# A change to a kernel

A Trainium2 kernel in raw Bass. Each change is traced through the code before it is run; then its result is given, and at the end why.

## The inputs

From the reference program:

~~~python
kernel_name = 'mk_adaln_d1_jaxref_r8_79fd5a'
_drawn_inputs = setup_inputs
def setup_inputs(seed: int=0):
    np.random.seed(seed)
    _w = jnp.asarray
    def _L0_attn_setup():
        import jax, jax.numpy as jnp
        import numpy as np
        B, S, E = (2, 256, 128)
        H, W_SIZE = (16, 128)
        D = E // H
        key = jax.random.key(seed)
        ks = jax.random.split(key, 7)
        std = 1.0 / np.sqrt(E)
        return {'x': jax.random.normal(ks[0], (B, S, E), dtype=jnp.float32), 'Wq': jax.random.normal(ks[1], (E, E), dtype=jnp.float32) * std, 'bq': jax.random.normal(ks[2], (E,), dtype=jnp.float32) * std, 'Wk': jax.random.normal(ks[3], (E, E), dtype=jnp.float32) * std, 'bk': jax.random.normal(ks[4], (E,), dtype=jnp.float32) * std, 'Wv': jax.random.normal(ks[5], (E, E), dtype=jnp.float32) * std, 'bv': jax.random.normal(ks[6], (E,), dtype=jnp.float32) * std}
    _L0_attn_in = _L0_attn_setup()
    def _L0_ffn_setup():
        import jax, jax.numpy as jnp
        import numpy as np
        D_MODEL = 128
        N_EXPERTS = 8
        TOP_K = 2
        FFN_HIDDEN = 4 * D_MODEL
        key = jax.random.key(seed)
        ks = jax.random.split(key, 6)
        def xavier(k, shape):
            fan_in, fan_out = (shape[-2], shape[-1])
            lim = jnp.sqrt(6.0 / (fan_in + fan_out))
            return jax.random.uniform(k, shape, jnp.float32, -lim, lim)
        x = jax.random.normal(ks[0], (4, 256, D_MODEL), jnp.float32)
        w_gate = xavier(ks[1], (N_EXPERTS, D_MODEL))
        W1 = xavier(ks[2], (N_EXPERTS, D_MODEL, FFN_HIDDEN))
        b1 = jnp.zeros((N_EXPERTS, FFN_HIDDEN), jnp.float32)
        W2 = xavier(ks[3], (N_EXPERTS, FFN_HIDDEN, D_MODEL))
        b2 = jnp.zeros((N_EXPERTS, D_MODEL), jnp.float32)
        return {'x': x, 'w_gate': w_gate, 'W1': W1, 'b1': b1, 'W2': W2, 'b2': b2}
    _L0_ffn_in = _L0_ffn_setup()
    _L0_c = _w((lambda *s: np.random.randn(*s).astype(np.float32) * 0.05)(32, 128))
    _L0_wmod = _w((lambda *s: np.random.randn(*s).astype(np.float32) * 0.05)(128, 6 * 128) * 128 ** (-0.5))
    _d = {'L0_attn_x': _L0_attn_in['x'], 'L0_attn_Wq': _L0_attn_in['Wq'], 'L0_attn_bq': _L0_attn_in['bq'], 'L0_attn_Wk': _L0_attn_in['Wk'], 'L0_attn_bk': _L0_attn_in['bk'], 'L0_attn_Wv': _L0_attn_in['Wv'], 'L0_attn_bv': _L0_attn_in['bv'], 'L0_ffn_w_gate': _L0_ffn_in['w_gate'], 'L0_ffn_W1': _L0_ffn_in['W1'], 'L0_ffn_b1': _L0_ffn_in['b1'], 'L0_ffn_W2': _L0_ffn_in['W2'], 'L0_ffn_b2': _L0_ffn_in['b2'], 'L0_c': _L0_c, 'L0_wmod': _L0_wmod}
    _x0 = _d['L0_attn_x']
    _d['L0_attn_x'] = jax.random.normal(jax.random.fold_in(jax.random.key(seed), 1), (32, 256, 128), dtype=_x0.dtype)
    del _x0
    return _d
def setup_inputs(seed=0):
    import zlib
    import numpy as np
    out = dict(_drawn_inputs(seed))
    spreads = {'L0_ffn_b1': (0.0, 0.764), 'L0_ffn_b2': (0.0, 0.611)}
    factors = {'L0_attn_bq': 8.0, 'L0_attn_bk': 8.0, 'L0_attn_bv': 8.0}
    for name, (base, spread) in spreads.items():
        noise = np.random.default_rng([zlib.crc32(name.encode()), seed]).standard_normal(out[name].shape)
        drawn = base * np.exp(spread * noise) if base else spread * noise
        out[name] = jnp.asarray(drawn.astype(out[name].dtype))
    for name, factor in factors.items():
        out[name] = (out[name] * factor).astype(out[name].dtype)
    return out
~~~

## The kernel

This version passes the check below. Parts that the changes do not touch are left out, as marked.

~~~python
from contextlib import ExitStack
import concourse.bass as bass
from concourse import mybir
P = 128
F32 = mybir.dt.float32
F32R = mybir.dt.float32r
BF16 = mybir.dt.bfloat16
I32 = mybir.dt.int32
ALU = mybir.AluOpType
ACT = mybir.ActivationFunctionType
AX_X = mybir.AxisListType.X
NB, S, E = 32, 256, 128
H, D = 16, 8
TOK = NB * S
WINDOW = 128
NBLK = S // WINDOW
HG = 4
GB = H // HG
CB = 2
CG = CB * GB
CT = CB * S
NT = CT // P
CHUNKS = NB // CB
GROUPS = CHUNKS * CG
R = S // H
C = S // R
CQ = C // 4
BODY = 2 * CG
BODIES = GROUPS // BODY
LAG = 15
SLOT = 32
SHIFT = 3 * D
NV = D + 1
EPS = 1e-5
MASKED = -1.0e30
U32 = mybir.dt.uint32
NE, TOPK = 8, 2
HID = 512
HC = HID // P
EXP = 2 * HID + HC + E
ROW = E + 2
TR = 256
REGION = TOK
STEPS = -(-(TOPK * TOK + NE * (TR - 1)) // (4 * TR)) * 4
SU = 4
TAB_STEPS = 20
POOL_SETUP = 31
FIN = 4
DVE_BIAS, DVE_SILU, DVE_WEIGHTS, DVE_MOD = 9, 21, 31, 51
def after(eng, sem, count):
    if not isinstance(count, int) or count > 0:
        eng.wait_ge(sem, count)
def live(i, n):
    return not isinstance(i, int) or 0 <= i < n
# ... lines 55 to 64 left out
NEWTON = 3
RSTD_STEPS = 3 + 3 * NEWTON
# ... lines 67 to 90 left out
def build(nc, x, wq, bq, wk, bk, wv, bv, w_gate, w1, b1, w2, b2, cond, wmod, out):
    with ExitStack() as ctx:
        def sb(name, shape, dt=F32):
            return ctx.enter_context(nc.sbuf_tensor(name, shape, dt))
        def passing(scope, name, shape, dt=F32):
            return scope.enter_context(nc.sbuf_tensor(name, shape, dt))
        def psum(name):
            return ctx.enter_context(nc.psum_tensor(name, [P, 512], F32))
        def sem(name):
            return ctx.enter_context(nc.semaphore(name))
        def dram(name, shape):
            return nc.dram_tensor(name, shape, F32, kind="Internal").ap()
        mod_rows = dram("mod_rows", [NB, 6, E])
# ... lines 104 to 110 left out
        pP = [psum("pPa"), psum("pPb")]
        pB = psum("pB")
        ident = sb("ident", [P, P])
# ... lines 114 to 117 left out
        row_id = sb("row_id", [P, 1], I32)
        row_bits = sb("row_bits", [P, 1], I32)
        low_mask = sb("low_mask", [P, 2])
        quad = sb("quad", [P, 1])
        bias_ind = sb("bias_ind", [P, 4, P], BF16)
        w_slot = sb("w_slot", [P, 2, C, SLOT])
        wvT = sb("wvT", [P, E])
        experts = sb("experts", [P, NE, EXP])
        bias_rep = experts[0:1, :, :].rearrange("o x n -> o (x n)")[:, 0:24 * 256].bitcast(BF16).rearrange(
            "o (r m) -> o r m", m=512)
        bias_lhs = sb("bias_lhs", [P, 2, CQ, P], BF16)
        bv_all = sb("bv_all", [P, E])
        scaleT = sb("scaleT", [P, 2, NB])
        shiftT = sb("shiftT", [P, 2, NB])
# ... lines 132 to 144 left out
        nshiftT = sb("nshiftT", [HG * NBLK, 2, P], F32R)
        with ExitStack() as setup:
            w_nat = passing(setup, "w_nat", [P, 3, E])
            bias_row = passing(setup, "bias_row", [1, 2, E])
            bias_rest = passing(setup, "bias_rest", [1, 2, E])
            bias_part = passing(setup, "bias_part", [1, 3, 2, E], BF16)
            c_in = passing(setup, "c_in", [P, E])
            c_exp = passing(setup, "c_exp", [P, E])
            siluT = passing(setup, "siluT", [P, NB])
# ... lines 154 to 181 left out
        wgT = sb("wgT", [P, NE])
# ... lines 183 to 236 left out
        s_ld = sem("s_ld")
        s_pool0 = sem("s_pool0")
        s_dve0 = sem("s_dve0")
        s_act0 = sem("s_act0")
        s_pe0 = sem("s_pe0")
        s_biasl = sem("s_biasl")
        s_mod = sem("s_mod")
        s_x = [sem("s_x0"), sem("s_x1")]
        s_stats = sem("s_stats")
# ... lines 246 to 254 left out
        s_q = sem("s_q")
        s_k = sem("s_k")
        s_v = sem("s_v")
        s_vst = sem("s_vst")
        s_vr = sem("s_vr")
# ... lines 260 to 285 left out
        s_ldx = sem("s_ldx")
# ... lines 287 to 332 left out
        s_fb = sem("s_fb")
        s_fc = sem("s_fc")
        s_fs = sem("s_fs")
        NLD = 8
        def hid_bank(r, c):
            bank = (pS1, pS2)[r][c // 2]
            return bank[:, (c % 2) * TR:(c % 2 + 1) * TR]
        def apart(eng, sem, count):
            if not isinstance(count, int):
                count = eng.to_reg(count)
                eng.wait_ge(s_ld, 16 * NLD)
            after(eng, sem, count)
        block = ctx.enter_context(nc.Block())
# ... lines 346 to 348 left out
        def rows_of(ap, i, n=1):
            return ap[bass.ds(i, n)]
        @block.sync
        def _(sp):
            for n, w in enumerate((wq, wk, wv)):
                sp.dma_start(w_nat[:, n, :], w).then_inc(s_ld, 16)
            for n, b in enumerate((bq, bk)):
                sp.dma_start(bias_row[0:1, n, :], b.rearrange("(o e) -> o e", o=1)).then_inc(s_ld, 16)
            sp.dma_start(bv_all[:, :], bv.rearrange("(o e) -> o e", o=1).to_broadcast([P, E])).then_inc(s_ld, 16)
            sp.wait_ge(s_pool0, 1)
            sp.dma_start(c_in[0:NB, :], cond).then_inc(s_ld, 16)
            sp.dma_start(wmod_sb[:, :, :], wmod.rearrange("k (m e) -> k m e", m=6)).then_inc(s_ld, 16)
            def load_x_at(t, par):
                apart(sp, s_xn, NT * (t - 1))
                sp.dma_start(x_in[:, par, :, :].rearrange("p (b k) e -> p b k e", b=CB),
                             rows_of(x_tok, CB * t, CB).rearrange("b p k e -> p b k e")).then_inc(s_x[par], 16)
            load_x_at(0, 0)
            load_x_at(1, 1)
            sp.wait_ge(s_pool0, 2)
            sp.wait_ge(s_dve0, DVE_BIAS)
            sp.dma_start(bias_lhs[0:12, :, :, :].rearrange("r n c m -> r n (c m)"),
                         bias_rep.rearrange("o (r n) m -> o r n m", n=2)).then_inc(s_biasl, 16)
            sp.wait_ge(s_biasl, 16)
            sp.dma_start(experts[:, :, 0:HID], w1.rearrange("x p n -> p x n")).then_inc(s_ldx, 16)
            for e in range(NE):
                sp.dma_start(experts[:, e, HID + HC:2 * HID + HC].rearrange("p (c d) -> p c d", c=HC),
                             w2[e].rearrange("(c p) d -> p c d", p=P)).then_inc(s_ldx, 16)
            sp.dma_start(experts[:, :, 2 * HID + HC:EXP],
                         b2.rearrange("(o x) d -> o x d", o=1).broadcast_to([P, NE, E])).then_inc(s_ldx, 16)
            sp.dma_start(b1_rows[:, :], b1.rearrange("x (c p) -> (x c) p", p=P)).then_inc(s_ldx, 16)
            sp.dma_start(wg_rows[:, :], w_gate).then_inc(s_ldx, 16)
            sp.wait_ge(s_dve0, DVE_MOD)
            sp.dma_start(mod_rows, mod_sb[:, :, :]).then_inc(s_mod, 16)
            sp.wait_ge(s_mod, 16)
            def store_v(u):
                apart(sp, s_v, u + 1)
                sp.dma_start(rows_of(v_rows, u).rearrange("o (a p) e -> p (o a) e", p=P),
                             v_tok[:, :, :]).then_inc(s_vst, 16)
# ... lines 387 to 395 left out
            def spread_q(u, par):
                apart(sp, s_q, CQ * (u + 1))
                apart(sp, s_s2, CG * HG * (u - 1))
                for h in range(HG):
                    rows = slice(SLOT * h, SLOT * h + SLOT)
                    sp.dma_start(q_diag[rows, par, :, h, :].bitcast(F32),
                                 q_pack[rows, :, :].bitcast(F32)).then_inc(s_qb, 16)
            store_v(0)
            load_v(0, 0)
            sp.wait_ge(s_pool0, 3)
            spread_q(0, 0)
            sp.wait_ge(s_pool0, POOL_SETUP)
            for e in range(NE):
                sp.dma_start(x_expert[e * REGION:e * REGION + TR].rearrange("(a p) w -> p a w", p=P),
                             pad_rows[:, :, :]).then_inc(s_pad, 16)
            def slot(it, g):
                G, T, s = BODY * it + g, 2 * it + g // CG, g % CG
                par = (g // CG) % 2
                if s == 2 and live(T + 2, CHUNKS):
                    load_x_at(T + 2, par)
                if live(G - 1, GROUPS):
                    apart(sp, s_tmcp, G)
                    gp = (g - 1) % BODY
                    for h in range(HG):
                        row = SLOT * h + SHIFT
                        sp.dma_start(
                            q_diag[row:row + 1, gp // CG, gp % CG, h, :].bitcast(F32).rearrange("o (k i) -> o k i", k=NBLK),
                            nshiftT[NBLK * h:NBLK * h + NBLK, (g - 1) % 2, :].bitcast(F32)).then_inc(s_m[(g - 1) % 2], 16)
                if s == 1 and live(T + 1, CHUNKS) and live(T, CHUNKS):
                    store_v(T + 1)
                if s == 4 and live(T + 1, CHUNKS) and live(T, CHUNKS):
                    load_v(T + 1, 1 - par)
                if s == 5 and live(T + 1, CHUNKS) and live(T, CHUNKS):
                    spread_q(T + 1, 1 - par)
                if g % GB == 2 and live(GB * it + g // GB - 2, NB):
                    B = GB * it + g // GB - 2
                    apart(sp, s_h2, B)
                    sp.dma_start(cs_all[:, :, :], rows_of(mod_rows, B)[:, 3:5, :].broadcast_to([P, 2, E])).then_inc(s_cs, 16)
                if g % GB == 1:
                    B = GB * it + g // GB
                    if live(B, NB):
                        apart(sp, s_fin, B - 1)
                        sp.dma_start(x_res[:, B_par(g), :, :],
                                     rows_of(x_tok, B).rearrange("b p k e -> p (b k) e")).then_inc(s_xr[B_par(g)], 16)
                        sp.dma_start(ga_all[:, B_par(g), :],
                                     rows_of(mod_rows, B)[:, 2, :].to_broadcast([P, E])).then_inc(s_xr[B_par(g)], 16)
                    if live(B - 2, NB):
                        apart(sp, s_fin, B - 1)
                        sp.dma_start(rows_of(x_mid_tok, B - 2).rearrange("b p k e -> p (b k) e"),
                                     x_new[:, B_par(g), :, :]).then_inc(s_st[B_par(g)], 16)
# ... lines 446 to 489 left out
        @block.gpsimd
        def _(pool):
            pool.memset(c_in[:, :], 0.0).then_inc(s_pool0, 1)
            pool.memset(bias_lhs[:, :, :, :], 0.0).then_inc(s_pool0, 1)
            pool.memset(q_diag[:, :, :, :, :].bitcast(F32).rearrange("p a g h i -> p (a g h i)"), 0.0).then_inc(s_pool0, 1)
            pool.memset(ident[:, :], 0.0).then_inc(s_pool0, 1)
            pool.memset(tri[:, :, :], 1.0).then_inc(s_pool0, 1)
            pool.memset(neg[:, :, :], 0.0).then_inc(s_pool0, 1)
            pool.memset(nfloor[:, :], 0.0).then_inc(s_pool0, 1)
            pool.memset(v_slot[:, :, :, :, :, :].rearrange("p a k g h d -> p (a k g h d)"), 0.0).then_inc(s_pool0, 1)
            pool.iota(row_id[:, :], pattern=[[0, 1]], base=0, channel_multiplier=1).then_inc(s_pool0, 1)
            pool.wait_ge(s_pool0, 9)
            pool.memset(v_slot[:, :, :, :, :, D:D + 1].rearrange("p a k g h d -> p (a k g h) d"), 1.0).then_inc(s_pool0, 1)
            pool.affine_select(out=ident[:, :], in_=ident[:, :], compare_op=ALU.not_equal, fill=1.0, base=0,
                               pattern=[[-1, P]], channel_multiplier=1).then_inc(s_pool0, 1)
            pool.affine_select(out=tri[:, 0, :], in_=tri[:, 0, :], compare_op=ALU.is_ge, fill=0.0, base=0,
                               pattern=[[-1, P]], channel_multiplier=1).then_inc(s_pool0, 1)
            pool.affine_select(out=tri[:, 1, :], in_=tri[:, 1, :], compare_op=ALU.is_ge, fill=0.0, base=-1,
                               pattern=[[1, P]], channel_multiplier=-1).then_inc(s_pool0, 1)
            pool.affine_select(out=neg[:, 0, :], in_=neg[:, 0, :], compare_op=ALU.is_gt, fill=MASKED, base=0,
                               pattern=[[-1, P]], channel_multiplier=1).then_inc(s_pool0, 1)
            pool.affine_select(out=neg[:, 1, :], in_=neg[:, 1, :], compare_op=ALU.is_ge, fill=MASKED, base=0,
                               pattern=[[1, P]], channel_multiplier=-1).then_inc(s_pool0, 1)
            pool.affine_select(out=nfloor[:, 1:2], in_=nfloor[:, 1:2], compare_op=ALU.not_equal, fill=-MASKED, base=0,
                               pattern=[[0, 1]], channel_multiplier=1).then_inc(s_pool0, 1)
# ... lines 515 to 532 left out
            def slot(it, g):
# ... lines 534 to 555 left out
                if g % GB == 3 and live(GB * it + g // GB - 1, NB):
                    B = GB * it + g // GB - 1
# ... lines 558 to 583 left out
                if g % GB == 0 and live(GB * it + g // GB - 2, NB):
                    B = GB * it + g // GB - 2
# ... lines 586 to 612 left out
        def _(dve):
            dve0 = [0]
            def step(ins):
                dve0[0] += 1
                ins.then_inc(s_dve0, 1)
                dve.wait_ge(s_dve0, dve0[0])
            dve.wait_ge(s_ld, 16 * NLD)
            step(dve.memset(bias_rep, 0.0))
            step(dve.tensor_scalar(bias_row[:, 0, :], bias_row[:, 0, :], float(D) ** -0.5, None, ALU.mult))
            step(dve.tensor_copy(bias_part[:, 0, :, :], bias_row[:, :, :]))
            step(dve.tensor_tensor(bias_rest[:, :, :], bias_row[:, :, :], bias_part[:, 0, :, :], ALU.subtract))
            step(dve.tensor_copy(bias_part[:, 1, :, :], bias_rest[:, :, :]))
            step(dve.tensor_tensor(bias_rest[:, :, :], bias_rest[:, :, :], bias_part[:, 1, :, :], ALU.subtract))
            step(dve.tensor_copy(bias_part[:, 2, :, :], bias_rest[:, :, :]))
            for a in range(3):
                for c in range(4):
                    for n in range(2):
                        for part in range(3):
                            for cq in range(CQ):
                                src = bias_part[:, a, n, (4 * cq + c) * D:(4 * cq + c + 1) * D]
                                dst = bias_rep[:, (a * 4 + c) * 2 + n, cq * P:(cq + 1) * P].rearrange("o (h m) -> o h m", h=HG)
                                last = dve.tensor_copy(dst[:, :, part * D:(part + 1) * D],
                                                       src.unsqueeze(1).broadcast_to([1, HG, D]))
            step(last)
            step(dve.memset(bias_rep.rearrange("o (r n) m -> o r n m", n=2)[:, 0:4, 1, :].rearrange(
                "o c (g m) -> o c g m", m=SLOT)[:, :, :, SHIFT:SHIFT + 1], 1.0))
            assert dve0[0] == DVE_BIAS
            dve.wait_ge(s_pool0, 9)
            step(dve.tensor_scalar(row_bits[:, :], row_id[:, :], 24, None, ALU.bitwise_and))
            step(dve.tensor_scalar(low_mask[:, 0:1], row_bits[:, :], 16.0, -1.0, ALU.is_equal, ALU.mult))
            step(dve.tensor_scalar(low_mask[:, 1:2], row_bits[:, :], 8.0, -1.0, ALU.is_equal, ALU.mult))
            step(dve.tensor_scalar(row_bits[:, :], row_id[:, :], 3, None, ALU.bitwise_and))
            step(dve.tensor_copy(quad[:, :], row_bits[:, :]))
            for c in range(4):
                step(dve.tensor_scalar(bias_ind[:, c, :], quad[:, 0:1].broadcast_to([P, P]), float(c), None, ALU.is_equal))
            dve.wait_ge(s_act0, 1)
            step(dve.tensor_scalar(c_exp[:, :], c_exp[:, :], 1.0, None, ALU.add))
            step(dve.reciprocal(c_exp[:, :], c_exp[:, :]))
            step(dve.tensor_tensor(c_in[:, :], c_in[:, :], c_exp[:, :], ALU.mult))
            assert dve0[0] == DVE_SILU
            dve.wait_ge(s_pe0, 1)
            for n in range(2):
                view = pP[0][:, n * P:(n + 1) * P].rearrange("p (c d) -> p c d", d=D)
                scale = float(D) ** -0.5 if n == 0 else 1.0
                step(dve.memset(w_slot[:, n, :, SHIFT:SLOT], 0.0))
                for part in range(3):
                    step(dve.tensor_scalar(w_slot[:, n, :, part * D:(part + 1) * D], view, scale, None, ALU.mult))
            step(dve.tensor_copy(wvT[:, :], pP[0][:, 2 * P:3 * P]))
            step(dve.tensor_copy(siluT[:, :], pP[0][:, 3 * P:3 * P + NB]))
            assert dve0[0] == DVE_WEIGHTS
            dve.wait_ge(s_pe0, 2)
            for half in range(2):
                step(dve.tensor_copy(mod_sb[:, 3 * half:3 * half + 3, :].rearrange("b m e -> b (m e)"),
                                     pP[half][0:NB, 0:3 * E]))
            for half in range(2):
                scale_m, gate_m = 3 * half + 1, 3 * half + 2
                step(dve.tensor_scalar(mod_sb[:, scale_m, :], mod_sb[:, scale_m, :], 1.0, None, ALU.add))
                step(dve.tensor_scalar(gate_sign[:, half, :], mod_sb[:, gate_m, :], 0.0, 2.0, ALU.is_ge, ALU.mult))
                step(dve.tensor_scalar(gate_sign[:, half, :], gate_sign[:, half, :], -1.0, None, ALU.add))
                step(dve.tensor_tensor(mod_sb[:, gate_m, :], mod_sb[:, gate_m, :], gate_sign[:, half, :], ALU.mult))
                step(dve.tensor_scalar(mod_sb[:, gate_m, :], mod_sb[:, gate_m, :], 0.25, None, ALU.max))
                step(dve.tensor_tensor(mod_sb[:, gate_m, :], mod_sb[:, gate_m, :], gate_sign[:, half, :], ALU.mult))
            for half in range(2):
                step(dve.tensor_copy(shiftT[:, half, :], pB[:, (2 * half) * NB:(2 * half + 1) * NB]))
                step(dve.tensor_scalar(scaleT[:, half, :], pB[:, (2 * half + 1) * NB:(2 * half + 2) * NB], 1.0, None, ALU.add))
            dve.wait_ge(s_pe0, 3)
            step(dve.tensor_copy(experts[:, :, HID:HID + HC], pP[0][:, 0:NE * HC].rearrange("p (x c) -> p x c", c=HC)))
            step(dve.tensor_copy(wgT[:, :], pP[0][:, NE * HC:NE * HC + NE]))
            assert dve0[0] == DVE_MOD
            def layer_stats(t, par, n):
                dve.wait_ge(s_x[par], 16 * (n + 1))
                after(dve, s_aggr, NT * t)
                for a in range(NT):
                    dve.bn_stats(stats[:, a, :], x_in[:, par, a, :]).then_inc(s_stats, 1)
# ... lines 687 to 701 left out
            def layer_terms(t, par, n):
                layer_stats(t, par, n)
                layer_mean(t)
                layer_guess(t)
                for k in range(NEWTON):
                    layer_newton(t, k)
                layer_offset(t)
            def values(u):
                dve.wait_ge(s_pB, (CQ + 1) * u + 1)
                after(dve, s_vst, 16 * u)
                dve.tensor_tensor(v_tok[:, :, :], pP[1][:, :].rearrange("p (a e) -> p a e", a=NT),
                                  bv_all[:, :].unsqueeze(1).broadcast_to([P, NT, E]), ALU.add).then_inc(s_v, 1)
            def pack(u, n, i, par):
                if n == 0:
                    dve.wait_ge(s_rq, CQ * u + i + 1)
                    if i == 0:
                        after(dve, s_qb, 16 * HG * u)
                    dst = q_pack[:, :, :]
                else:
                    dve.wait_ge(s_rk, CQ * u + i + 1)
                    if i == 0:
                        after(dve, s_s2, CG * HG * (u - 1))
                    dst = k_pack[:, par, :, :]
                dst = dst.rearrange("p g i -> p (g i)").rearrange("p (n c) -> p c n", c=C)[:, 4 * i:4 * i + 4, :]
                dve.scalar_tensor_tensor(out=dst, in0=rounded[:, n, :, :].bitcast(F32), scalar=low_mask[:, n:n + 1],
                                         in1=pP[n][:, :].rearrange("p (c n) -> p c n", c=4),
                                         op0=ALU.mult, op1=ALU.add).then_inc(s_q if n == 0 else s_k, 1)
# ... lines 729 to 795 left out
            def gates(B, b):
                dve.wait_ge(s_ginv, B + 1)
                dve.tensor_tensor(h2_rows[:, b, :, :, E + 1].rearrange("p e k -> p k e"), top_exp[:, :, 0:TOPK],
                                  gate_inv[:, :].unsqueeze(2).broadcast_to([P, NBLK, TOPK]), ALU.mult).then_inc(s_gate, 1)
            dve.wait_ge(s_pool0, POOL_SETUP)
            layer_terms(0, 0, 0)
            values(0)
            for i in range(CQ):
                pack(0, 0, i, 0)
                pack(0, 1, i, 0)
            layer_terms(1, 1, 0)
            def slot(it, g):
                G, T, s = BODY * it + g, 2 * it + g // CG, g % CG
                par = (g // CG) % 2
                prep = live(T + 1, CHUNKS) and live(T, CHUNKS)
                def maxima(h):
                    dve.wait_ge(s_s1, HG * G + h + 1)
                    dve.tensor_reduce(row_max[:, g % 2, h, :], pS1[h % 2][:, :].rearrange("p (k j) -> p k j", k=NBLK),
                                      AX_X, ALU.max).then_inc(s_red, 1)
                B, j = GB * it + g // GB, g % GB
                b = (g // GB) % 2
# ... lines 817 to 922 left out
            assert tab[0] == TAB_STEPS
            dve.wait_ge(s_pv, GROUPS)
            dve.wait_ge(s_mk, NB)
            dve.wait_ge(s_ldx, 16 * (NE + 4))
            def weights(st, r):
                e = dve.value_load(table[0:1, 1, bass.ds(st, 1)], min_val=0, max_val=NE - 1)
                after(dve, s_y, st - SU + 1)
                after(dve, s_ysum, st - SU + 1)
                dve.tensor_copy(w_ring[:, r, :], experts[:, bass.ds(e, 1), :].rearrange("p o n -> p (o n)")).then_inc(s_w, 1)
            def turned(st, r, x):
                dve.wait_ge(s_xt, st + 1)
                dve.tensor_copy(xsT[:, r, :], pB[:, 0:TR]).then_inc(s_xtc, 1)
                after(dve, s_ysc, 16 * NBLK * (st - SU + 1))
                dve.tensor_copy(dest[:, x, :], xs[:, x, :, E]).then_inc(s_dest, 1)
# ... lines 937 to 967 left out
        def _(act):
            act.wait_ge(s_ld, 16 * NLD)
            act.activation(c_exp[:, :], c_in[:, :], ACT.Exp, scale=-1.0).then_inc(s_act0, 1)
            def modulate(u):
                act.wait_ge(s_pA, (CQ + 1) * u + 1)
                after(act, s_pB, (CQ + 1) * u)
                for b in range(CB):
                    act.activation(hT[:, b * S:(b + 1) * S], pP[0][:, b * S:(b + 1) * S], ACT.Identity,
                                   scale=scaleT[:, 0, bass.ds(CB * u + b, 1)],
                                   bias=shiftT[:, 0, bass.ds(CB * u + b, 1)]).then_inc(s_hT, 1)
            def round_piece(u, n, i):
                act.wait_ge(s_pB if n else s_pA, (CQ + 1) * u + 2 + i)
                act.activation(rounded[:, n, :, :].rearrange("p c n -> p (c n)"), pP[n][:, :],
                               ACT.Copy).then_inc(s_rk if n else s_rq, 1)
            def normalise(t, par):
                act.wait_ge(s_off, t + 1)
                after(act, s_pA, (CQ + 1) * (t - 1) + 1)
                for a in range(NT):
                    act.activation(xn[:, a, :], x_in[:, par, a, :], ACT.Identity, scale=rstd[:, a:a + 1],
                                   bias=mean_off[:, a:a + 1]).then_inc(s_xn, 1)
            normalise(0, 0)
            act.wait_ge(s_dve0, DVE_MOD)
            modulate(0)
            for i in range(CQ):
                round_piece(0, 0, i)
                round_piece(0, 1, i)
            normalise(1, 1)
            def slot(it, g):
                G, T, s = BODY * it + g, 2 * it + g // CG, g % CG
                par = (g // CG) % 2
# ... lines 998 to 1061 left out
            def expert_step(it, u):
# ... lines 1063 to 1071 left out
                if live(st - 1, STEPS):
# ... lines 1073 to 1075 left out
                    for k in range(NBLK):
                        act.activation(y_out[:, q, k, :], y_sum[:, q, k, :], ACT.Copy,
                                       scale=xs[:, (u - 1) % SU, k, E + 1:E + 2]).then_inc(s_yout, 1)
            over_steps(act, expert_step)
        @block.tensor
        def _(pe):
            pe.wait_ge(s_pool0, 17)
            pe.wait_ge(s_dve0, DVE_SILU)
            for n in range(3):
                pe.transpose(pP[0][:, n * P:(n + 1) * P], w_nat[:, n, :], ident[:, :])
            pe.transpose(pP[0][:, 3 * P:4 * P], c_in[:, :], ident[:, :]).then_inc(s_pe0, 1)
            pe.wait_ge(s_dve0, DVE_WEIGHTS)
            for half in range(2):
                pe.matmul(pP[half][0:NB, 0:3 * E], siluT[:, :], wmod_sb[:, 3 * half:3 * half + 3, :].rearrange("k m e -> k (m e)"),
                          start=True, stop=True)
            for half in range(2):
                for m in range(2):
                    last = pe.matmul(pB[:, (2 * half + m) * NB:(2 * half + m + 1) * NB], wmod_sb[:, 3 * half + m, :],
                                     siluT[:, :], start=True, stop=True)
            last.then_inc(s_pe0, 1)
            pe.wait_ge(s_dve0, DVE_MOD - 2)
            pe.wait_ge(s_ldx, 16 * (NE + 4))
            pe.transpose(pP[0][:, 0:NE * HC], b1_rows[:, :], ident[0:NE * HC, 0:NE * HC])
            pe.transpose(pP[0][:, NE * HC:NE * HC + NE], wg_rows[:, :], ident[0:NE, 0:NE]).then_inc(s_pe0, 1)
            pe.wait_ge(s_dve0, DVE_MOD)
            def tokens(u):
                pe.wait_ge(s_xn, NT * (u + 1))
                after(pe, s_q, CQ * u)
                for a in range(NT):
                    last = pe.transpose(pP[0][:, a * P:(a + 1) * P], xn[:, a, :], ident[:, :])
                last.then_inc(s_pA, 1)
            def values(u):
                pe.wait_ge(s_hT, CB * (u + 1))
                after(pe, s_k, CQ * u)
                for a in range(NT):
                    last = pe.matmul(pP[1][:, a * P:(a + 1) * P], hT[:, a * P:(a + 1) * P], wvT[:, :], start=True, stop=True)
                last.then_inc(s_pB, 1)
            def project(u, n, i):
                if n == 0:
                    pe.wait_ge(s_hT, CB * (u + 1))
                    after(pe, s_q, CQ * u + i)
                else:
                    pe.wait_ge(s_v, u + 1)
                    after(pe, s_k, CQ * u + i)
                pe.matmul(pP[n][:, :], bias_lhs[:, n, i, :], bias_ind[:, :, :].rearrange("p c n -> p (c n)"),
                          start=True, stop=False, skip_group_check=True)
                heads = hT[:, :].rearrange("p (g h r) -> p h g r", h=HG, r=R)
                for c in range(4):
                    for h in range(HG):
                        last = pe.matmul(pP[n][SLOT * h:SLOT * h + SLOT, c * P:(c + 1) * P].rearrange("p (g r) -> p g r", r=R),
                                         w_slot[:, n, 4 * i + c, :], heads[:, h], start=False, stop=(c == 3),
                                         skip_group_check=True)
                last.then_inc(s_pB if n else s_pA, 1)
            tokens(0)
            values(0)
            for i in range(CQ):
                project(0, 0, i)
                project(0, 1, i)
            def slot(it, g):
                G, T, s = BODY * it + g, 2 * it + g // CG, g % CG
                B, j = GB * it + g // GB, g % GB
                par = (g // CG) % 2
# ... lines 1138 to 1289 left out
_INS = ["L0_attn_x", "L0_attn_Wq", "L0_attn_bq", "L0_attn_Wk", "L0_attn_bk", "L0_attn_Wv", "L0_attn_bv",
        "L0_ffn_w_gate", "L0_ffn_W1", "L0_ffn_b1", "L0_ffn_W2", "L0_ffn_b2", "L0_c", "L0_wmod"]
_OUTS = [((NB, S, E), "float32")]
def kernel(**inputs):
# ... lines 1294 to 1299 left out
    for name in _INS:
        a = _np.ascontiguousarray(inputs[name])
        arrays[f"in_{name}_dram"] = a
        args.append(nc.dram_tensor(f"in_{name}_dram", a.shape, _mybir.dt.from_np(a.dtype), kind="ExternalInput").ap())
    for i, (shape, dtype) in enumerate(_OUTS):
        dt = _mybir.dt.from_np(_np.dtype(dtype))
        args.append(nc.dram_tensor(f"out_{i}_dram", shape, dt, kind="ExternalOutput").ap())
# ... lines 1307 to 1310 left out
~~~

## The check

Each version is built for the chip and then run in the instruction-level simulator with its race detector on. The run must end, and the outputs must be finite and agree with the reference within bounds. A version can fail by a data race, a semaphore race, a deadlock, NaN or inf, wrong values, a read of memory that it has not written, or a refusal by the build. The simulator fills memory that was never written with NaN and refuses most reads of bytes that still belong to an earlier tile. The race detector takes semaphore waits and drains, with what follows from them, as order. Queue order serves between TensorE's matmuls and transposes, except in the row-tile case below; on another engine it does not order a compute instruction's write after an earlier compute instruction's read, whatever the distance. It also counts as data races, when nothing orders them, two engines on one PSUM bank and 32-partition quadrant, reads included; two matmuls from different row tiles of one tiling mode into one bank and quadrant; and two Pool instructions in which different Q7 cores both read or both write the same 16 partitions, the cores being counted from each operand's start partition. A wait on an engine's compute instruction covers its earlier compute instructions. Most reads of SBUF or PSUM bytes last written under another tensor's name are refused, padding included.

## Change 1, to the kernel above

~~~diff
--- before.py
+++ after.py
@@ -46,7 +46,7 @@
 TAB_STEPS = 20
 POOL_SETUP = 31
 FIN = 4
-DVE_BIAS, DVE_SILU, DVE_WEIGHTS, DVE_MOD = 9, 21, 31, 51
+DVE_SILU, DVE_WEIGHTS, DVE_MOD, DVE_COLUMNS, DVE_BIAS, DVE_ROWS, DVE_LATE = 3, 13, 15, 19, 48, 54, 56
 def after(eng, sem, count):
     if not isinstance(count, int) or count > 0:
         eng.wait_ge(sem, count)
@@ -123,8 +123,6 @@
         w_slot = sb("w_slot", [P, 2, C, SLOT])
         wvT = sb("wvT", [P, E])
         experts = sb("experts", [P, NE, EXP])
-        bias_rep = experts[0:1, :, :].rearrange("o x n -> o (x n)")[:, 0:24 * 256].bitcast(BF16).rearrange(
-            "o (r m) -> o r m", m=512)
         bias_lhs = sb("bias_lhs", [P, 2, CQ, P], BF16)
         bv_all = sb("bv_all", [P, E])
         scaleT = sb("scaleT", [P, 2, NB])
@@ -145,9 +143,12 @@
         nshiftT = sb("nshiftT", [HG * NBLK, 2, P], F32R)
         with ExitStack() as setup:
             w_nat = passing(setup, "w_nat", [P, 3, E])
-            bias_row = passing(setup, "bias_row", [1, 2, E])
-            bias_rest = passing(setup, "bias_rest", [1, 2, E])
-            bias_part = passing(setup, "bias_part", [1, 3, 2, E], BF16)
+            bias_row = passing(setup, "bias_row", [3 * 4, 2, CQ, D])
+            bias_rest = passing(setup, "bias_rest", [3 * 4, 2, CQ, D])
+            bias_part = passing(setup, "bias_part", [3 * 4, 3, 2, CQ, D], BF16)
+            bias_mine = passing(setup, "bias_mine", [3 * 4, 3, 2, CQ, D], BF16)
+            part_row = passing(setup, "part_row", [P, 3])
+            bias_bits = passing(setup, "bias_bits", [P, 1], I32)
             c_in = passing(setup, "c_in", [P, E])
             c_exp = passing(setup, "c_exp", [P, E])
             siluT = passing(setup, "siluT", [P, NB])
@@ -239,7 +240,8 @@
         s_dve0 = sem("s_dve0")
         s_act0 = sem("s_act0")
         s_pe0 = sem("s_pe0")
-        s_biasl = sem("s_biasl")
+        s_late = sem("s_late")
+        s_bias = sem("s_bias")
         s_mod = sem("s_mod")
         s_x = [sem("s_x0"), sem("s_x1")]
         s_stats = sem("s_stats")
@@ -333,7 +335,7 @@
         s_fb = sem("s_fb")
         s_fc = sem("s_fc")
         s_fs = sem("s_fs")
-        NLD = 8
+        NLD = 6
         def hid_bank(r, c):
             bank = (pS1, pS2)[r][c // 2]
             return bank[:, (c % 2) * TR:(c % 2 + 1) * TR]
@@ -352,8 +354,6 @@
         def _(sp):
             for n, w in enumerate((wq, wk, wv)):
                 sp.dma_start(w_nat[:, n, :], w).then_inc(s_ld, 16)
-            for n, b in enumerate((bq, bk)):
-                sp.dma_start(bias_row[0:1, n, :], b.rearrange("(o e) -> o e", o=1)).then_inc(s_ld, 16)
             sp.dma_start(bv_all[:, :], bv.rearrange("(o e) -> o e", o=1).to_broadcast([P, E])).then_inc(s_ld, 16)
             sp.wait_ge(s_pool0, 1)
             sp.dma_start(c_in[0:NB, :], cond).then_inc(s_ld, 16)
@@ -364,22 +364,12 @@
                              rows_of(x_tok, CB * t, CB).rearrange("b p k e -> p b k e")).then_inc(s_x[par], 16)
             load_x_at(0, 0)
             load_x_at(1, 1)
-            sp.wait_ge(s_pool0, 2)
-            sp.wait_ge(s_dve0, DVE_BIAS)
-            sp.dma_start(bias_lhs[0:12, :, :, :].rearrange("r n c m -> r n (c m)"),
-                         bias_rep.rearrange("o (r n) m -> o r n m", n=2)).then_inc(s_biasl, 16)
-            sp.wait_ge(s_biasl, 16)
-            sp.dma_start(experts[:, :, 0:HID], w1.rearrange("x p n -> p x n")).then_inc(s_ldx, 16)
-            for e in range(NE):
-                sp.dma_start(experts[:, e, HID + HC:2 * HID + HC].rearrange("p (c d) -> p c d", c=HC),
-                             w2[e].rearrange("(c p) d -> p c d", p=P)).then_inc(s_ldx, 16)
-            sp.dma_start(experts[:, :, 2 * HID + HC:EXP],
-                         b2.rearrange("(o x) d -> o x d", o=1).broadcast_to([P, NE, E])).then_inc(s_ldx, 16)
-            sp.dma_start(b1_rows[:, :], b1.rearrange("x (c p) -> (x c) p", p=P)).then_inc(s_ldx, 16)
-            sp.dma_start(wg_rows[:, :], w_gate).then_inc(s_ldx, 16)
-            sp.wait_ge(s_dve0, DVE_MOD)
-            sp.dma_start(mod_rows, mod_sb[:, :, :]).then_inc(s_mod, 16)
-            sp.wait_ge(s_mod, 16)
+            for n, b in enumerate((bq, bk)):
+                for a in range(3):
+                    sp.dma_start(bias_row[4 * a:4 * a + 4, n, :, :],
+                                 b.rearrange("(q c d) -> c q d", c=4, d=D)).then_inc(s_bias, 16)
+            sp.dma_start(b1_rows[:, :], b1.rearrange("x (c p) -> (x c) p", p=P)).then_inc(s_late, 16)
+            sp.dma_start(wg_rows[:, :], w_gate).then_inc(s_late, 16)
             def store_v(u):
                 apart(sp, s_v, u + 1)
                 sp.dma_start(rows_of(v_rows, u).rearrange("o (a p) e -> p (o a) e", p=P),
@@ -400,10 +390,20 @@
                     rows = slice(SLOT * h, SLOT * h + SLOT)
                     sp.dma_start(q_diag[rows, par, :, h, :].bitcast(F32),
                                  q_pack[rows, :, :].bitcast(F32)).then_inc(s_qb, 16)
+            sp.wait_ge(s_pool0, 10)
             store_v(0)
             load_v(0, 0)
-            sp.wait_ge(s_pool0, 3)
+            sp.wait_ge(s_pool0, 6)
             spread_q(0, 0)
+            sp.wait_ge(s_dve0, DVE_ROWS)
+            sp.dma_start(mod_rows, mod_sb[:, :, :]).then_inc(s_mod, 16)
+            sp.wait_ge(s_mod, 16)
+            sp.dma_start(experts[:, :, 0:HID], w1.rearrange("x p n -> p x n")).then_inc(s_ldx, 16)
+            for e in range(NE):
+                sp.dma_start(experts[:, e, HID + HC:2 * HID + HC].rearrange("p (c d) -> p c d", c=HC),
+                             w2[e].rearrange("(c p) d -> p c d", p=P)).then_inc(s_ldx, 16)
+            sp.dma_start(experts[:, :, 2 * HID + HC:EXP],
+                         b2.rearrange("(o x) d -> o x d", o=1).broadcast_to([P, NE, E])).then_inc(s_ldx, 16)
             sp.wait_ge(s_pool0, POOL_SETUP)
             for e in range(NE):
                 sp.dma_start(x_expert[e * REGION:e * REGION + TR].rearrange("(a p) w -> p a w", p=P),
@@ -490,18 +490,19 @@
         @block.gpsimd
         def _(pool):
             pool.memset(c_in[:, :], 0.0).then_inc(s_pool0, 1)
+            pool.memset(ident[:, :], 0.0).then_inc(s_pool0, 1)
+            pool.iota(row_id[:, :], pattern=[[0, 1]], base=0, channel_multiplier=1).then_inc(s_pool0, 1)
+            pool.wait_ge(s_pool0, 3)
+            pool.affine_select(out=ident[:, :], in_=ident[:, :], compare_op=ALU.not_equal, fill=1.0, base=0,
+                               pattern=[[-1, P]], channel_multiplier=1).then_inc(s_pool0, 1)
             pool.memset(bias_lhs[:, :, :, :], 0.0).then_inc(s_pool0, 1)
             pool.memset(q_diag[:, :, :, :, :].bitcast(F32).rearrange("p a g h i -> p (a g h i)"), 0.0).then_inc(s_pool0, 1)
-            pool.memset(ident[:, :], 0.0).then_inc(s_pool0, 1)
             pool.memset(tri[:, :, :], 1.0).then_inc(s_pool0, 1)
             pool.memset(neg[:, :, :], 0.0).then_inc(s_pool0, 1)
             pool.memset(nfloor[:, :], 0.0).then_inc(s_pool0, 1)
             pool.memset(v_slot[:, :, :, :, :, :].rearrange("p a k g h d -> p (a k g h d)"), 0.0).then_inc(s_pool0, 1)
-            pool.iota(row_id[:, :], pattern=[[0, 1]], base=0, channel_multiplier=1).then_inc(s_pool0, 1)
-            pool.wait_ge(s_pool0, 9)
+            pool.wait_ge(s_pool0, 10)
             pool.memset(v_slot[:, :, :, :, :, D:D + 1].rearrange("p a k g h d -> p (a k g h) d"), 1.0).then_inc(s_pool0, 1)
-            pool.affine_select(out=ident[:, :], in_=ident[:, :], compare_op=ALU.not_equal, fill=1.0, base=0,
-                               pattern=[[-1, P]], channel_multiplier=1).then_inc(s_pool0, 1)
             pool.affine_select(out=tri[:, 0, :], in_=tri[:, 0, :], compare_op=ALU.is_ge, fill=0.0, base=0,
                                pattern=[[-1, P]], channel_multiplier=1).then_inc(s_pool0, 1)
             pool.affine_select(out=tri[:, 1, :], in_=tri[:, 1, :], compare_op=ALU.is_ge, fill=0.0, base=-1,
@@ -616,69 +617,15 @@
                 dve0[0] += 1
                 ins.then_inc(s_dve0, 1)
                 dve.wait_ge(s_dve0, dve0[0])
+            def free_step(ins):
+                dve0[0] += 1
+                ins.then_inc(s_dve0, 1)
             dve.wait_ge(s_ld, 16 * NLD)
-            step(dve.memset(bias_rep, 0.0))
-            step(dve.tensor_scalar(bias_row[:, 0, :], bias_row[:, 0, :], float(D) ** -0.5, None, ALU.mult))
-            step(dve.tensor_copy(bias_part[:, 0, :, :], bias_row[:, :, :]))
-            step(dve.tensor_tensor(bias_rest[:, :, :], bias_row[:, :, :], bias_part[:, 0, :, :], ALU.subtract))
-            step(dve.tensor_copy(bias_part[:, 1, :, :], bias_rest[:, :, :]))
-            step(dve.tensor_tensor(bias_rest[:, :, :], bias_rest[:, :, :], bias_part[:, 1, :, :], ALU.subtract))
-            step(dve.tensor_copy(bias_part[:, 2, :, :], bias_rest[:, :, :]))
-            for a in range(3):
-                for c in range(4):
-                    for n in range(2):
-                        for part in range(3):
-                            for cq in range(CQ):
-                                src = bias_part[:, a, n, (4 * cq + c) * D:(4 * cq + c + 1) * D]
-                                dst = bias_rep[:, (a * 4 + c) * 2 + n, cq * P:(cq + 1) * P].rearrange("o (h m) -> o h m", h=HG)
-                                last = dve.tensor_copy(dst[:, :, part * D:(part + 1) * D],
-                                                       src.unsqueeze(1).broadcast_to([1, HG, D]))
-            step(last)
-            step(dve.memset(bias_rep.rearrange("o (r n) m -> o r n m", n=2)[:, 0:4, 1, :].rearrange(
-                "o c (g m) -> o c g m", m=SLOT)[:, :, :, SHIFT:SHIFT + 1], 1.0))
-            assert dve0[0] == DVE_BIAS
-            dve.wait_ge(s_pool0, 9)
-            step(dve.tensor_scalar(row_bits[:, :], row_id[:, :], 24, None, ALU.bitwise_and))
-            step(dve.tensor_scalar(low_mask[:, 0:1], row_bits[:, :], 16.0, -1.0, ALU.is_equal, ALU.mult))
-            step(dve.tensor_scalar(low_mask[:, 1:2], row_bits[:, :], 8.0, -1.0, ALU.is_equal, ALU.mult))
-            step(dve.tensor_scalar(row_bits[:, :], row_id[:, :], 3, None, ALU.bitwise_and))
-            step(dve.tensor_copy(quad[:, :], row_bits[:, :]))
-            for c in range(4):
-                step(dve.tensor_scalar(bias_ind[:, c, :], quad[:, 0:1].broadcast_to([P, P]), float(c), None, ALU.is_equal))
             dve.wait_ge(s_act0, 1)
             step(dve.tensor_scalar(c_exp[:, :], c_exp[:, :], 1.0, None, ALU.add))
             step(dve.reciprocal(c_exp[:, :], c_exp[:, :]))
             step(dve.tensor_tensor(c_in[:, :], c_in[:, :], c_exp[:, :], ALU.mult))
             assert dve0[0] == DVE_SILU
-            dve.wait_ge(s_pe0, 1)
-            for n in range(2):
-                view = pP[0][:, n * P:(n + 1) * P].rearrange("p (c d) -> p c d", d=D)
-                scale = float(D) ** -0.5 if n == 0 else 1.0
-                step(dve.memset(w_slot[:, n, :, SHIFT:SLOT], 0.0))
-                for part in range(3):
-                    step(dve.tensor_scalar(w_slot[:, n, :, part * D:(part + 1) * D], view, scale, None, ALU.mult))
-            step(dve.tensor_copy(wvT[:, :], pP[0][:, 2 * P:3 * P]))
-            step(dve.tensor_copy(siluT[:, :], pP[0][:, 3 * P:3 * P + NB]))
-            assert dve0[0] == DVE_WEIGHTS
-            dve.wait_ge(s_pe0, 2)
-            for half in range(2):
-                step(dve.tensor_copy(mod_sb[:, 3 * half:3 * half + 3, :].rearrange("b m e -> b (m e)"),
-                                     pP[half][0:NB, 0:3 * E]))
-            for half in range(2):
-                scale_m, gate_m = 3 * half + 1, 3 * half + 2
-                step(dve.tensor_scalar(mod_sb[:, scale_m, :], mod_sb[:, scale_m, :], 1.0, None, ALU.add))
-                step(dve.tensor_scalar(gate_sign[:, half, :], mod_sb[:, gate_m, :], 0.0, 2.0, ALU.is_ge, ALU.mult))
-                step(dve.tensor_scalar(gate_sign[:, half, :], gate_sign[:, half, :], -1.0, None, ALU.add))
-                step(dve.tensor_tensor(mod_sb[:, gate_m, :], mod_sb[:, gate_m, :], gate_sign[:, half, :], ALU.mult))
-                step(dve.tensor_scalar(mod_sb[:, gate_m, :], mod_sb[:, gate_m, :], 0.25, None, ALU.max))
-                step(dve.tensor_tensor(mod_sb[:, gate_m, :], mod_sb[:, gate_m, :], gate_sign[:, half, :], ALU.mult))
-            for half in range(2):
-                step(dve.tensor_copy(shiftT[:, half, :], pB[:, (2 * half) * NB:(2 * half + 1) * NB]))
-                step(dve.tensor_scalar(scaleT[:, half, :], pB[:, (2 * half + 1) * NB:(2 * half + 2) * NB], 1.0, None, ALU.add))
-            dve.wait_ge(s_pe0, 3)
-            step(dve.tensor_copy(experts[:, :, HID:HID + HC], pP[0][:, 0:NE * HC].rearrange("p (x c) -> p x c", c=HC)))
-            step(dve.tensor_copy(wgT[:, :], pP[0][:, NE * HC:NE * HC + NE]))
-            assert dve0[0] == DVE_MOD
             def layer_stats(t, par, n):
                 dve.wait_ge(s_x[par], 16 * (n + 1))
                 after(dve, s_aggr, NT * t)
@@ -797,13 +744,76 @@
                 dve.wait_ge(s_ginv, B + 1)
                 dve.tensor_tensor(h2_rows[:, b, :, :, E + 1].rearrange("p e k -> p k e"), top_exp[:, :, 0:TOPK],
                                   gate_inv[:, :].unsqueeze(2).broadcast_to([P, NBLK, TOPK]), ALU.mult).then_inc(s_gate, 1)
-            dve.wait_ge(s_pool0, POOL_SETUP)
             layer_terms(0, 0, 0)
+            dve.wait_ge(s_pe0, 1)
+            free_step(dve.tensor_copy(siluT[:, :], pP[0][:, 3 * P:3 * P + NB]))
+            for n in range(2):
+                view = pP[0][:, n * P:(n + 1) * P].rearrange("p (c d) -> p c d", d=D)
+                scale = float(D) ** -0.5 if n == 0 else 1.0
+                free_step(dve.memset(w_slot[:, n, :, SHIFT:SLOT], 0.0))
+                for part in range(3):
+                    free_step(dve.tensor_scalar(w_slot[:, n, :, part * D:(part + 1) * D], view, scale, None, ALU.mult))
+            step(dve.tensor_copy(wvT[:, :], pP[0][:, 2 * P:3 * P]))
+            assert dve0[0] == DVE_WEIGHTS
+            dve.wait_ge(s_pe0, 2)
+            for half in range(2):
+                free_step(dve.tensor_copy(mod_sb[:, 3 * half:3 * half + 3, :].rearrange("b m e -> b (m e)"),
+                                          pP[half][0:NB, 0:3 * E]))
+            assert dve0[0] == DVE_MOD
+            for half in range(2):
+                free_step(dve.tensor_copy(shiftT[:, half, :], pB[:, (2 * half) * NB:(2 * half + 1) * NB]))
+                free_step(dve.tensor_scalar(scaleT[:, half, :], pB[:, (2 * half + 1) * NB:(2 * half + 2) * NB], 1.0, None, ALU.add))
+            dve.wait_ge(s_dve0, DVE_COLUMNS)
+            assert dve0[0] == DVE_COLUMNS
+            dve.wait_ge(s_pool0, 5)
+            free_step(dve.tensor_scalar(row_bits[:, :], row_id[:, :], 24, None, ALU.bitwise_and))
+            step(dve.tensor_scalar(bias_bits[:, :], row_id[:, :], 12, None, ALU.bitwise_and))
+            free_step(dve.tensor_scalar(low_mask[:, 0:1], row_bits[:, :], 16.0, -1.0, ALU.is_equal, ALU.mult))
+            free_step(dve.tensor_scalar(low_mask[:, 1:2], row_bits[:, :], 8.0, -1.0, ALU.is_equal, ALU.mult))
+            for part in range(3):
+                free_step(dve.tensor_scalar(part_row[:, part:part + 1], bias_bits[:, :], float(4 * part), None, ALU.is_equal))
+            dve.wait_ge(s_bias, 16 * 6)
+            step(dve.tensor_scalar(bias_row[:, 0, :, :], bias_row[:, 0, :, :], float(D) ** -0.5, None, ALU.mult))
+            step(dve.tensor_copy(bias_part[:, 0, :, :, :], bias_row[:, :, :, :]))
+            step(dve.tensor_tensor(bias_rest[:, :, :, :], bias_row[:, :, :, :], bias_part[:, 0, :, :, :], ALU.subtract))
+            step(dve.tensor_copy(bias_part[:, 1, :, :, :], bias_rest[:, :, :, :]))
+            step(dve.tensor_tensor(bias_rest[:, :, :, :], bias_rest[:, :, :, :], bias_part[:, 1, :, :, :], ALU.subtract))
+            step(dve.tensor_copy(bias_part[:, 2, :, :, :], bias_rest[:, :, :, :]))
+            step(dve.tensor_scalar(bias_mine[:, 0, :, :, :], bias_part[:, 0, :, :, :], part_row[0:12, 0:1], None, ALU.mult))
+            for part in range(1, 3):
+                step(dve.scalar_tensor_tensor(out=bias_mine[:, part, :, :, :], in0=bias_part[:, part, :, :, :],
+                                              scalar=part_row[0:12, part:part + 1], in1=bias_mine[:, part - 1, :, :, :],
+                                              op0=ALU.mult, op1=ALU.add))
+            for n in range(2):
+                for part in range(3):
+                    dst = bias_lhs[0:12, n, :, :].rearrange("r q (h m) -> r q h m", h=HG)[:, :, :, part * D:(part + 1) * D]
+                    free_step(dve.tensor_copy(dst, bias_mine[:, 2, n, :, :].unsqueeze(2).broadcast_to([12, CQ, HG, D])))
+            free_step(dve.memset(bias_lhs[0:4, 1, :, :].rearrange("r q (h m) -> r (q h) m", h=HG)[:, :, SHIFT:SHIFT + 1], 1.0))
+            step(dve.tensor_scalar(row_bits[:, :], row_id[:, :], 3, None, ALU.bitwise_and))
+            step(dve.tensor_copy(quad[:, :], row_bits[:, :]))
+            for c in range(4):
+                free_step(dve.tensor_scalar(bias_ind[:, c, :], quad[:, 0:1].broadcast_to([P, P]), float(c), None, ALU.is_equal))
+            assert dve0[0] == DVE_BIAS, dve0[0]
             values(0)
+            layer_terms(1, 1, 0)
             for i in range(CQ):
                 pack(0, 0, i, 0)
                 pack(0, 1, i, 0)
-            layer_terms(1, 1, 0)
+            dve.wait_ge(s_dve0, DVE_BIAS)
+            rows = mod_sb[:, :, :].rearrange("b (l m) e -> b l m e", m=3)
+            scales, held = rows[:, :, 1, :], rows[:, :, 2, :]
+            free_step(dve.tensor_scalar(scales, scales, 1.0, None, ALU.add))
+            step(dve.tensor_scalar(gate_sign[:, :, :], held, 0.0, 2.0, ALU.is_ge, ALU.mult))
+            step(dve.tensor_scalar(gate_sign[:, :, :], gate_sign[:, :, :], -1.0, None, ALU.add))
+            step(dve.tensor_tensor(held, held, gate_sign[:, :, :], ALU.mult))
+            step(dve.tensor_scalar(held, held, 0.25, None, ALU.max))
+            step(dve.tensor_tensor(held, held, gate_sign[:, :, :], ALU.mult))
+            assert dve0[0] == DVE_ROWS
+            dve.wait_ge(s_pe0, 3)
+            step(dve.tensor_copy(experts[:, :, HID:HID + HC], pP[0][:, 0:NE * HC].rearrange("p (x c) -> p x c", c=HC)))
+            step(dve.tensor_copy(wgT[:, :], pP[0][:, NE * HC:NE * HC + NE]))
+            assert dve0[0] == DVE_LATE
+            dve.wait_ge(s_pool0, POOL_SETUP)
             def slot(it, g):
                 G, T, s = BODY * it + g, 2 * it + g // CG, g % CG
                 par = (g // CG) % 2
@@ -923,7 +933,7 @@
             assert tab[0] == TAB_STEPS
             dve.wait_ge(s_pv, GROUPS)
             dve.wait_ge(s_mk, NB)
-            dve.wait_ge(s_ldx, 16 * (NE + 4))
+            dve.wait_ge(s_ldx, 16 * (NE + 2))
             def weights(st, r):
                 e = dve.value_load(table[0:1, 1, bass.ds(st, 1)], min_val=0, max_val=NE - 1)
                 after(dve, s_y, st - SU + 1)
@@ -986,12 +996,12 @@
                     act.activation(xn[:, a, :], x_in[:, par, a, :], ACT.Identity, scale=rstd[:, a:a + 1],
                                    bias=mean_off[:, a:a + 1]).then_inc(s_xn, 1)
             normalise(0, 0)
-            act.wait_ge(s_dve0, DVE_MOD)
+            act.wait_ge(s_dve0, DVE_COLUMNS)
             modulate(0)
+            normalise(1, 1)
             for i in range(CQ):
                 round_piece(0, 0, i)
                 round_piece(0, 1, i)
-            normalise(1, 1)
             def slot(it, g):
                 G, T, s = BODY * it + g, 2 * it + g // CG, g % CG
                 par = (g // CG) % 2
@@ -1079,7 +1089,7 @@
             over_steps(act, expert_step)
         @block.tensor
         def _(pe):
-            pe.wait_ge(s_pool0, 17)
+            pe.wait_ge(s_pool0, 4)
             pe.wait_ge(s_dve0, DVE_SILU)
             for n in range(3):
                 pe.transpose(pP[0][:, n * P:(n + 1) * P], w_nat[:, n, :], ident[:, :])
@@ -1093,11 +1103,7 @@
                     last = pe.matmul(pB[:, (2 * half + m) * NB:(2 * half + m + 1) * NB], wmod_sb[:, 3 * half + m, :],
                                      siluT[:, :], start=True, stop=True)
             last.then_inc(s_pe0, 1)
-            pe.wait_ge(s_dve0, DVE_MOD - 2)
-            pe.wait_ge(s_ldx, 16 * (NE + 4))
-            pe.transpose(pP[0][:, 0:NE * HC], b1_rows[:, :], ident[0:NE * HC, 0:NE * HC])
-            pe.transpose(pP[0][:, NE * HC:NE * HC + NE], wg_rows[:, :], ident[0:NE, 0:NE]).then_inc(s_pe0, 1)
-            pe.wait_ge(s_dve0, DVE_MOD)
+            pe.wait_ge(s_dve0, DVE_COLUMNS)
             def tokens(u):
                 pe.wait_ge(s_xn, NT * (u + 1))
                 after(pe, s_q, CQ * u)
@@ -1128,9 +1134,16 @@
                 last.then_inc(s_pB if n else s_pA, 1)
             tokens(0)
             values(0)
+            pe.wait_ge(s_dve0, DVE_BIAS)
             for i in range(CQ):
                 project(0, 0, i)
                 project(0, 1, i)
+            pe.wait_ge(s_late, 32)
+            pe.wait_ge(s_q, CQ)
+            pe.transpose(pP[0][:, 0:NE * HC], b1_rows[:, :], ident[0:NE * HC, 0:NE * HC])
+            pe.transpose(pP[0][:, NE * HC:NE * HC + NE], wg_rows[:, :], ident[0:NE, 0:NE]).then_inc(s_pe0, 1)
+            pe.wait_ge(s_dve0, DVE_LATE)
+            pe.wait_ge(s_pool0, 17)
             def slot(it, g):
                 G, T, s = BODY * it + g, 2 * it + g // CG, g % CG
                 B, j = GB * it + g // GB, g % GB
~~~

### Trace

1. Hunks in order.
   - Constants: `s_dve0` milestones are renumbered, from `DVE_SILU` 3 to `DVE_LATE` 56.
   - Allocation: `bias_rep` (alias of `experts`) goes. `bias_row`, `bias_rest` and `bias_part` shrink to 12 partitions. `bias_mine`, `part_row` and `bias_bits` are new.
   - Semaphores: `s_biasl` goes, `s_late` and `s_bias` come, `NLD` goes from 8 to 6.
   - SP: six bias loads; `b1_rows` and `wg_rows` on `s_late`; `mod_rows` and expert loads move behind `spread_q(0, 0)`.
   - Pool: `ident` and `row_id` come first.
   - DVE: setup is reordered around `layer_terms(0,0,0)`, with `free_step` lacking a wait. Row modulation and the expert bias copies come after the packs, and `layer_terms(1,1,0)` before them.
   - ACT: waits for `DVE_COLUMNS`; `normalise(1, 1)` comes earlier.
   - PE: first wait is 4; the b1/gate transposes into `pP[0]` follow the projections.

2. DVE counts.
   - c_exp, reciprocal, product: 3.
   - `siluT` 4, two times four for `w_slot` 12, `wvT` 13 = `DVE_WEIGHTS`.
   - Two mod copies 15, four column copies 19.
   - `row_bits`, `bias_bits` 21; `low_mask` 23; `part_row` 26; scale 27; five split steps 32; `bias_mine` 35; six copies 41; memset 42; `row_bits`, `quad` 44; four `bias_ind` 48 = `DVE_BIAS`.
   - Six row steps 54, two copies 56. Every assert holds.

3. DMA counts. `s_ld` receives 3 weights, `bv_all`, `cond`, `wmod`: 6 × 16 = 96 = 16 * NLD. `s_bias` gets 2 × 3 × 16 = 96, waited as `16 * 6`. `s_late` gets 32, waited in full. `s_ldx` gets 1 + 8 + 1 = 10, waited as `NE + 2`. Each wait takes the full sum; the Trainium skill on DMA warns that two transfers in flight on one semaphore can fill a partial count.

4. Pool counts: c_in 1, ident 2, iota 3, ident select 4, bias_lhs 5, q_diag 6, tri 7, neg 8, nfloor 9, v_slot 10, ones 11, tri 12 and 13, neg 14 and 15, nfloor 16. From 12 on the numbers equal the old ones, so 17 and 31 keep their meaning. The ident select reads its memset after `wait_ge(s_pool0, 3)`; tri, neg and nfloor are selected after 10.

5. Does the new bias layout hold the old values? CQ = 4, D = 8. `b.rearrange("(q c d) -> c q d")` puts b[(4q+c)*8+d] on row 4a+c, the old index `(4 * cq + c) * D`. `bias_bits` = row & 12 is 0, 4 or 8 on rows 0–3, 4–7, 8–11, so `part_row` picks part a. `bias_mine[:, 2]` is therefore the exact bf16 part, since the other terms are zero. The copy shapes are [12,4,4,8] on both sides. The 1.0 goes to rows 0–3, n = 1, column 24 of every 32, as before. Values agree.

6. Can a `free_step` be read too soon? `row_bits` is read by `low_mask` after the `bias_bits` step waited for 21. `part_row` is read after later steps. `row_bits` is rewritten after many waited steps, which cover the `low_mask` reads. `bias_lhs` pieces occupy columns 0–7, 8–15, 16–23 and 24, all disjoint. `bias_ind` is waited by PE at 48. `scales` and `held` are different rows of `mod_sb`, and SP waits for 54. All are ordered.

7. Who orders the Pool memset of `bias_lhs` before the DVE copies? `dve.wait_ge(s_pool0, 5)` stands before them; PE then waits `DVE_BIAS`. `row_id` is iota number 3, covered too. Operand starts are all partition 0.

8. PSUM walk.
   - PE transposes into `pP[0]`, DVE reads it, PE waits 13 before overwriting it. Matmuls fill `pP[0]`, `pP[1]`, `pB`; DVE reads them through 19 and PE waits for 19.
   - `tokens(0)` writes `pP[0]`, ACT reads it under `s_pA` ≥ 1. `values(0)` writes `pP[1]` after `s_hT` 2. `project(0,0,0)` overwrites `pP[0]` after `s_hT` 2; `project(0,1,0)` needs `s_v` 1.
   - Middle trip i = 2: `project(0,0,2)` needs `s_q` ≥ 2, so `pack(0,0,1)` has read the bank.
   - Last: the b1 transposes wait `s_q` ≥ 4, hence ACT's rounding and DVE's last pack of `pP[0]` are done. PE goes on only at 56. No pair collides.

9. Can the new order cycle? DVE runs `layer_terms(0)`, setup, `values(0)`, `layer_terms(1)`, packs. ACT runs normalise(0), modulate(0), normalise(1), rounding. `normalise(1, 1)` needs `s_off` 2, made before DVE asks for `s_rq` 1, and `s_pA` ≥ 1 from `tokens(0)`. `values(0)` needs `s_pB` 1, which PE raises before its `DVE_BIAS` wait. SP issues `s_late` loads before waiting for `s_v`; SP's wait for 54 needs nothing SP issues later. In the printed lines there is no cycle.

10. `v_slot` and `q_diag`: DVE no longer waits for 31 before `values(0)`. Could a load overtake a memset? `sp.wait_ge(s_pool0, 10)` precedes `store_v(0)` and `load_v(0, 0)`, covering both zero memsets. The ones memset is number 11 and touches column D only; the body of `load_v` is left out, so its exact target is unseen. PE waits 17 before the slots.

11. `experts`: DVE writes HID to HID+HC; the DMAs write 0 to HID and HID+HC onward. The bytes are disjoint, although the two are now unordered.

12. Setup storage. The `passing` tensors are released at the end of `setup`, so later tensors may lie on them. `layer_terms(0,0,0)` now precedes the `w_nat` read, and the `mod_rows` DMA is no longer ahead of `spread_q(0, 0)`, so slot 0 could write while it reads `mod_sb`. Whether a tensor written that early lies there is in left-out allocation lines; nothing printed shows an overlap. `nshiftT`, a slot tensor, is allocated before `setup`, and `wgT`, allocated after, is written only at step 56, after all PE setup reads, leaving just the DMA read of `mod_sb`, which SP started after 54. That leaves `wgT` against `mod_sb`: `w_nat` comes first in the scope, but final addresses are unseen.

13. `layer_terms(0,0,0)` also runs before any direct DVE wait on Pool. Its helpers are partly left out; printed `layer_stats` reads only `x_in` under `s_x`. This stays open without evidence of a fault.

14. Weighing: counts, values, banks and wait order all close. The riskiest new access is the b1 transpose into `pP[0]`, closed by `pe.wait_ge(s_q, CQ)`. The remaining doubt is a data race over reused setup storage or an unseen Pool constant. The forecast is a pass.

Verdict before the run: it passes the check (chance of passing: 66 in 100).

### Result

The version passed the check.

## Why change 1 passed

A near version failed with a data race:

~~~text
RaceCondition: Single-core race (core 0)
WRITE(v_slot) without proper synchronization with prior op WRITE(v_slot) which is Pool instruction #15, but this WRITE is only synchronized with Pool instructions through #10. The current op is SDMA packets on HWDGE queue of SP (qSPDynamicHW) engines 0,1,2,3,4,5,6,7,8,9,10,11,12,13,14,15 (#15 on engine 0).
Prior Instruction I-1092 :  PL Memset out=[dt.float32@v_slot_set:[[4096, 128], [1, 4096]]] mode=Const constant=0  update:S[s_pool0]++1
[cut]
~~~

From that version to this one:

~~~diff
--- before.py
+++ after.py
@@ -241,4 +241,5 @@
         s_act0 = sem("s_act0")
         s_pe0 = sem("s_pe0")
+        s_late = sem("s_late")
         s_bias = sem("s_bias")
         s_mod = sem("s_mod")
@@ -368,4 +369,6 @@
                     sp.dma_start(bias_row[4 * a:4 * a + 4, n, :, :],
                                  b.rearrange("(q c d) -> c q d", c=4, d=D)).then_inc(s_bias, 16)
+            sp.dma_start(b1_rows[:, :], b1.rearrange("x (c p) -> (x c) p", p=P)).then_inc(s_late, 16)
+            sp.dma_start(wg_rows[:, :], w_gate).then_inc(s_late, 16)
             def store_v(u):
                 apart(sp, s_v, u + 1)
@@ -388,4 +391,5 @@
                     sp.dma_start(q_diag[rows, par, :, h, :].bitcast(F32),
                                  q_pack[rows, :, :].bitcast(F32)).then_inc(s_qb, 16)
+            sp.wait_ge(s_pool0, 10)
             store_v(0)
             load_v(0, 0)
@@ -401,6 +405,4 @@
             sp.dma_start(experts[:, :, 2 * HID + HC:EXP],
                          b2.rearrange("(o x) d -> o x d", o=1).broadcast_to([P, NE, E])).then_inc(s_ldx, 16)
-            sp.dma_start(b1_rows[:, :], b1.rearrange("x (c p) -> (x c) p", p=P)).then_inc(s_ldx, 16)
-            sp.dma_start(wg_rows[:, :], w_gate).then_inc(s_ldx, 16)
             sp.wait_ge(s_pool0, POOL_SETUP)
             for e in range(NE):
@@ -794,8 +796,8 @@
             assert dve0[0] == DVE_BIAS, dve0[0]
             values(0)
+            layer_terms(1, 1, 0)
             for i in range(CQ):
                 pack(0, 0, i, 0)
                 pack(0, 1, i, 0)
-            layer_terms(1, 1, 0)
             dve.wait_ge(s_dve0, DVE_BIAS)
             rows = mod_sb[:, :, :].rearrange("b (l m) e -> b l m e", m=3)
@@ -932,5 +934,5 @@
             dve.wait_ge(s_pv, GROUPS)
             dve.wait_ge(s_mk, NB)
-            dve.wait_ge(s_ldx, 16 * (NE + 4))
+            dve.wait_ge(s_ldx, 16 * (NE + 2))
             def weights(st, r):
                 e = dve.value_load(table[0:1, 1, bass.ds(st, 1)], min_val=0, max_val=NE - 1)
@@ -1137,5 +1139,5 @@
                 project(0, 0, i)
                 project(0, 1, i)
-            pe.wait_ge(s_ldx, 16 * (NE + 4))
+            pe.wait_ge(s_late, 32)
             pe.wait_ge(s_q, CQ)
             pe.transpose(pP[0][:, 0:NE * HC], b1_rows[:, :], ident[0:NE * HC, 0:NE * HC])
~~~

The easiest place to break was the early start of the attention prologue. The change removes `dve.wait_ge(s_pool0, POOL_SETUP)` from in front of `layer_terms(0, 0, 0)` and `values(0)`. SP's `store_v(0)` waits for `s_v`, so that DVE wait used to stand, through `s_v`, between Pool's setup and SP's `load_v(0, 0)`. The zero memset of `v_slot` is the tenth `s_pool0` increment in the new Pool order, and `sp.wait_ge(s_pool0, 10)` before `store_v(0)` now orders it before the load.

The near version lacks that line. Its message names a `WRITE(v_slot)` by SDMA packets of SP's queue against the Pool memset `constant=0` with `update:S[s_pool0]++1`. It says the write was synchronized with Pool only through #10, while the memset is #15. The SDMA write is `load_v(0, 0)` by elimination, although its body is left out: the printed `store_v` writes `v_rows`, `spread_q` writes `q_diag`, and SP's slots come after its own wait for `POOL_SETUP`. The rule, that a DMA write needs a semaphore path from another engine's earlier write, comes from the message and the stated check.

The other differing lines (`s_late`, the place of `layer_terms(1, 1, 0)`) do not touch `v_slot`. The ones memset is increment eleven and is not covered by the wait for 10; it writes column `D:D + 1`, and the pass fits a load that leaves that column alone.

On a chip. No chip run of this version is shown, and a pass in the simulator leaves that open.

The trace in hindsight. The forecast was right. Step 10 decided it: it asked whether a load could overtake the memset, named `sp.wait_ge(s_pool0, 10)` and counted increment 10 correctly. The milestones 3, 13, 15, 19, 48, 54, 56 and the sums 96, 96, 32 and 10 × 16 recount correctly.

Step 10 is also right in "covering both zero memsets": in the new order q_diag is increment 6 and v_slot 10, so the wait for 10 covers both, and the later `sp.wait_ge(s_pool0, 6)` adds nothing. Step 1 is false in "shrink to 12 partitions": `bias_row`, `bias_rest` and `bias_part` had one partition and now have 12, and only their length along each partition shrinks. The verdict does not rest on it.

Steps 12 and 13 rested on left-out allocation lines and helpers; the run found no fault there in the simulator. The target columns of `load_v` were unseen in step 10.

To carry over. When a wait for a setup engine is removed or moved later on one engine, list the DMAs that were ordered after the setup writes only through that engine's semaphore, and check that each has a wait counted in the new setup order.
